# A change to a kernel

A Trainium2 kernel in raw Bass. Each change is traced through the code before it is run; then its result is given, and at the end why.

## The inputs

From the reference program:

~~~python
kernel_name = 'mk_conv_seq_d2_conv_nchw256_r2_7018dc'
~~~

The reference program's inputs, by name, type and shape:

~~~text
x: float32 [4, 128, 32, 32]
L0_conv_W_in1: float32 [512, 128]
L0_conv_conv_w1: float32 [256, 4]
L0_conv_conv_b1: float32 [256]
L0_conv_W_x1: float32 [40, 256]
L0_conv_W_dt1: float32 [256, 8]
L0_conv_b_dt1: float32 [256]
L0_conv_A_log1: float32 [256, 16]
L0_conv_D_skip1: float32 [256]
L0_conv_W_out1: float32 [128, 256]
L0_conv_W_in2: float32 [512, 128]
L0_conv_conv_w2: float32 [256, 4]
L0_conv_conv_b2: float32 [256]
L0_conv_W_x2: float32 [40, 256]
L0_conv_W_dt2: float32 [256, 8]
L0_conv_b_dt2: float32 [256]
L0_conv_A_log2: float32 [256, 16]
L0_conv_D_skip2: float32 [256]
L0_conv_W_out2: float32 [128, 256]
L1_conv_gamma0: float32 [128]
L1_conv_beta0: float32 [128]
L1_conv_w0: float32 [128, 128, 3, 3]
L1_conv_gamma1: float32 [128]
L1_conv_beta1: float32 [128]
L1_conv_w1: float32 [128, 128, 3, 3]
~~~

## The kernel

This version passes the check below. Parts that the changes do not touch are left out, as marked.

~~~python
from contextlib import ExitStack
import concourse.bass as bass
from concourse import mybir
ALU = mybir.AluOpType
ACT = mybir.ActivationFunctionType
AX = mybir.AxisListType
F32 = mybir.dt.float32
BF16 = mybir.dt.bfloat16
F32R = mybir.dt.float32r
NB, C, H, W = 4, 128, 32, 32
HW = H * W
D = C
L = W
E_IN = 2 * D
HALVES = E_IN // 128
NST = 16
RANK = D // 16
VECTORS = 3
KCONV = 4
TOKENS = NB * HW
CHUNK = 512
CSEQ = CHUNK // L
BLOCKS = CHUNK // 128
MAMBAS = 2
CHUNKS_PER_IMAGE = HW // CHUNK
ITEMS_PER_IMAGE = CHUNKS_PER_IMAGE * MAMBAS
ITEMS = NB * ITEMS_PER_IMAGE
LAST = ITEMS * NST
BC = 2 * NST
PARTS = 2
LPAD = KCONV - 1
TAPS = 9
EPS = 1e-5
TILES = NB * 2
# ... lines 35 to 39 left out
PAIRS = 2
# ... lines 41 to 43 left out
TURNED = (1, 3, 6, 7, 10, 13, 14, 15)
PLAIN = tuple(s for s in range(NST) if s not in TURNED)
POOL_C = (0, 1, 2, 3, 7, 8, 10, 12, 14, 15)
DVE_C = tuple(s for s in range(NST) if s not in POOL_C)
B_GROUPS = ((0,), (2,), (4, 5), (8, 9), (11, 12))
# ... lines 49 to 62 left out
PE_DBC = 6
PE_DT = 7
PE_B_TOK = 9
PE_U_TOK = (11, 12)
# ... lines 67 to 70 left out
ACT_B_TOK = 12
ACT_U_TOK = (13, 14)
POOL_U = 8
LATE_SUMS = sum(e < 0 for states in PE_SUMS.values() for e in states)
# ... lines 75 to 81 stand in the diff
LAST_DECAYS = {1: (2, 3), 2: (4, 5), 3: (6,), 4: (7,), 6: (8, 9), 7: (10,), 9: (11, 12), 10: (13,), 12: (14,), 13: (15,)}
LAST_PRODUCTS = {0: (5,), 1: (6,), 3: (7,), 4: (9,), 5: (10,), 7: (12,), 8: (13,), 10: (14,), 12: (15,)}
# ... lines 84 to 90 left out
def ahead(n):
    return LAST - NST + LAST_TURNED[2] if n == LAST - NST + TURNED[2] else n
def is_turned(n):
    return n % NST in (TURNED if n < LAST - NST else LAST_TURNED)
def before_turned(n):
    m = min(n, LAST - NST)
    return before(TURNED, m) + sum(s < n - m for s in LAST_TURNED)
# ... lines 98 to 106 left out
def mamba_conv_kernel(nc, t, out):
    x = t["x"]
    ctx = ExitStack()
    with ctx:
# ... lines 111 to 115 left out
        ident2 = sb("ident2", [128, 64])
        d_diag = [sb(f"d_diag{m}", [128, HALVES, 64]) for m in range(2)]
# ... lines 118 to 125 left out
        XROWS = BC + RANK
# ... lines 127 to 142 left out
        conv_b, b_dt, d_skip = ([vectors[m][:, HALVES * v:HALVES * v + HALVES] for m in range(2)]
# ... lines 144 to 156 left out
        k_raw = [tok[:, n * C * TAPS:(n + 1) * C * TAPS] for n in range(2)]
        k_sign = [tok[:, (4 + n) * C * TAPS // 2:(5 + n) * C * TAPS // 2].bitcast(BF16) for n in range(2)]
# ... lines 159 to 168 left out
        u_tok = sb("u_tok", [128, BLOCKS, E_IN])
        b_tok = [sb(f"b_tok{m}", [128, BLOCKS, NST]) for m in range(2)]
        product = [sb(f"product{j}", [128, BLOCKS, E_IN]) for j in range(PRODUCTS)]
        dbc = sb("dbc", [XROWS, CHUNK])
        wide = sb("wide", [128, len(PLAIN) + NST, CHUNK])
        b_wide, c_wide = wide[:, 0:len(PLAIN), :], wide[:, len(PLAIN):, :]
# ... lines 175 to 182 left out
        nothing = nothing_f.bitcast(F32R)
# ... lines 184 to 191 left out
        banks = ctx.enter_context(nc.psum_tensor("bank", [128, 8, CHUNK], F32))
        bank = [banks[:, i, :] for i in range(8)]
        pair = [banks[:, HALVES * j:HALVES * j + HALVES, :] for j in range(PAIRS)]
        y_sum = banks[:, 4:6, :]
        work = [bank[6], bank[7]]
# ... lines 197 to 205 left out
        load_k = sem("load_k")
# ... lines 207 to 209 left out
        twin_ready = sem("twin_ready")
# ... lines 211 to 213 left out
        k_signed = sem("k_signed")
        k_mm = sem("k_mm")
        k_copied = sem("k_copied")
        k_summed = sem("k_summed")
        k_mean_ready = sem("k_mean_ready")
        setup_mm = sem("setup_mm")
        setup_act = sem("setup_act")
        setup_dve = sem("setup_dve")
# ... lines 222 to 224 left out
        b_tok_mm = sem("b_tok_mm")
# ... lines 226 to 230 left out
        b_tok_ready = sem("b_tok_ready")
        dt_ready = sem("dt_ready")
        u_ready = sem("u_ready")
        dt_far = sem("dt_far")
        u_tok_ready = sem("u_tok_ready")
        product_ready = sem("product_ready")
# ... lines 237 to 239 left out
        b_loaded = [sem(f"b_loaded{q}") for q in range(len(B_GROUPS))]
        c_loaded = [sem(f"c_loaded{q}") for q in range(len(C_GROUPS))]
        plain_decay = sem("plain_decay")
        plain_input = sem("plain_input")
# ... lines 244 to 247 left out
        diag_ready = sem("diag_ready")
# ... lines 249 to 265 left out
        def wait(eng, semaphore, count):
            if count > 0:
                eng.wait_ge(semaphore, count)
# ... lines 269 to 293 left out
        def tile(n):
            return state[:, n % SLOTS, :, :]
        def flat(halves):
            return halves.rearrange("p h n -> p (h n)")
        def over_halves(row):
            return row.unsqueeze(1).to_broadcast([128, HALVES, CHUNK])
# ... lines 300 to 312 left out
        def load_w_x(eng, m):
            w = t[f"L0_conv_W_x{m + 1}"]
            eng.dma_start(w_x_raw[m][0:BC, :], w[RANK:RANK + BC, :]).then_inc(load_small[m], 16)
            eng.dma_start(w_x_raw[m][BC:XROWS, :], w[0:RANK, :]).then_inc(load_small[m], 16)
# ... lines 317 to 320 left out
        def load_w_dt(eng, m):
            eng.wait_ge(zeros, m + 1)
# ... lines 323 to 327 left out
        def load_w_out(eng, m):
            rows = t[f"L0_conv_W_out{m + 1}"].rearrange("c (h i q) -> c i h q", h=HALVES, i=2)
            for i in range(2):
                eng.dma_start(w_out_raw[m][:, 128 * i:128 * i + 128].rearrange("c (h q) -> c h q", h=HALVES),
                              rows[:, i, :, :]).then_inc(load_out[m], 16)
# ... lines 333 to 335 left out
        K_LOADS = 16 * 2
        def tap_groups(m):
            return [("tap", m, [w_tap_raw[m][:, h, k, :] for k in range(KCONV)], 128, (0, 128),
                     w_tap[m][:, h, :, :].rearrange("p k e -> p (k e)")) for h in range(HALVES)]
        def z_group(m):
            return ("z", m, [w_in_raw[m][:, HALVES + h, :] for h in range(HALVES)], 128, (0, 128),
                    w_z[m][:, :, :].rearrange("p i (h q) -> p h i q", h=HALVES))
        def small_groups(m):
            return [("small", m, [vectors_raw[m]], VECTORS * HALVES, (0, 128), vectors[m][:, :]),
                    ("small", m, [w_x_raw[m][:, 128 * h:128 * h + 128] for h in range(HALVES)], XROWS, (0, 128),
                     w_x[m][:, :, :].rearrange("p a e -> p (a e)")),
                    ("small", m, [w_dt_raw[m][:, h, :] for h in range(HALVES)], 128, (BC, XROWS), w_dt[m][BC:, :])]
        def out_group(m):
            return ("out", m, [w_out_raw[m][:, 128 * h:128 * h + 128] for h in range(HALVES)], 128, (0, 128),
                    w_out[m][:, :, :].rearrange("p a e -> p (a e)"))
# ... lines 351 to 376 stand in the diff
            if what == "x":
# ... lines 378 to 384 stand in the diff
            load_w_in(sp, 0)
            load_w_x(sp, 0)
# ... lines 387 to 401 stand in the diff
                    sp.dma_start(beta[n][:, :], t[f"L1_conv_beta{n}"].rearrange("(p a) -> p a", a=1)).then_inc(load_norm, 16)
            def store_rows(k):
                if k >= 2:
                    for q in range(len(B_GROUPS)):
                        sp.wait_ge(b_loaded[q], 16 * (k - 1))
                    for q in range(len(C_GROUPS)):
                        sp.wait_ge(c_loaded[q], 16 * (k - 1))
                sp.wait_ge(dbc_ready, k + 1)
                sp.dma_start(bc_rows[k % 2], dbc[0:BC, :]).then_inc(rows_stored, 16)
                sp.wait_ge(rows_stored, 16 * (k + 1))
            def spread(wide, first, k, row, count, loaded):
                sp.dma_start(wide[:, first:first + count, :].rearrange("p s n -> p (s n)"),
                             bc_rows[k % 2][row:row + count, :].rearrange("s n -> (s n)").unsqueeze(0)
                             .to_broadcast([128, count * CHUNK])).then_inc(loaded, 16)
            def spread_b(k, q):
                states = B_GROUPS[q]
                if k > 0:
                    sp.wait_ge(plain_input, before_plain(NST * (k - 1) + states[-1] + 1))
                spread(b_wide, PLAIN.index(states[0]), k, states[0], len(states), b_loaded[q])
            def spread_c(k, q):
                if k > 0:
                    for s in C_GROUPS[q]:
                        wait_output(sp, NST * (k - 1) + s)
                spread(c_wide, C_GROUPS[q][0], k, NST + C_GROUPS[q][0], len(C_GROUPS[q]), c_loaded[q])
            for k in range(ITEMS):
# ... lines 427 to 442 left out
                if k % ITEMS_PER_IMAGE == ITEMS_PER_IMAGE - 1:
                    b = k // ITEMS_PER_IMAGE
                    sp.wait_ge(z_mm, 2 * (k + 1))
                    sp.dma_start(res[b], x[b].rearrange("c h w -> c (h w)")).then_inc(load_res[b], 16)
            for n in range(TILES):
                sp.wait_ge(y_ready, n + 1)
                b, half = n // 2, n % 2
                sp.dma_start(out[b].rearrange("c h w -> c (h w)")[:, half * CHUNK:(half + 1) * CHUNK],
                             res_half(n)).then_inc(y_stored, 16)
            sp.wait_ge(y_stored, 16 * TILES)
        @block.gpsimd
        def _(pool):
# ... lines 455 to 461 left out
            pool.memset(ident2[:, :], 0.0).then_inc(consts, 1)
            for i in range(2):
                pool.wait_ge(consts, 4)
                if i > 0:
                    pool.wait_ge(twin_ready, i)
                pool.affine_select(out=ident2[:, :], in_=ident2[:, :], compare_op=ALU.not_equal, fill=1.0,
                                   base=-64 * i, pattern=[[-1, 64]], channel_multiplier=1).then_inc(twin_ready, 1)
            def times_b(n):
# ... lines 470 to 476 stand in the diff
                pool.tensor_tensor(tile(n), u[:, :, :], over_halves(b_wide[:, PLAIN.index(s), :]),
                                   ALU.mult).then_inc(plain_input, 1)
            def times_c(n):
# ... lines 480 to 483 left out
                pool.tensor_tensor(tile(n), tile(n), over_halves(c_wide[:, n % NST, :]),
                                   ALU.mult).then_inc(output_pool, 1)
            def prepare(k, s):
# ... lines 487 to 489 left out
                if s == POOL_U:
                    wait(pool, dt_ready, HALVES * (k + 1))
                    wait(pool, xc_ready, 2 * k + 2)
                    wait(pool, u_tok_mm, 2 * k)
                    wait(pool, plain_input, before_plain(NST * k))
                    if k > 0:
                        pool.tensor_tensor(u[:, :, :], dt[m][:, :, :], xc[m][:, :, :], ALU.mult).then_inc(u_ready, 1)
                    wait(pool, u_ready, k + 1)
                    pool.memset(dt[m][:, :, :].rearrange("p h (q l) -> p (h q) l", l=L)[:, :, 0:1],
                                FAR).then_inc(dt_far, 1)
            def pads():
                wait(pool, plain_input, before_plain(LAST))
                for s in range(COVERED):
                    wait_output(pool, LAST - NST + s)
                for part in range(PARTS):
                    pool.memset(parts[part][:, 0:PART:PADDED], 0.0).then_inc(pads_ready, 1)
# ... lines 506 to 508 left out
            for k in range(-1, ITEMS):
                for s in range(NST):
                    n = NST * k + s
                    times_c(n - 1)
                    for b in POOL_B.get(s, ()):
# ... lines 514 to 518 left out
        def _(act):
            def copy(o, i_):
                return act.activation(o, i_, ACT.Copy)
            load_conv_w(act, 0)
            load_x_tokens(act, 0)
# ... lines 524 to 530 stand in the diff
                act.wait_ge(a_exp, m + 1)
                act.wait_ge(zeros, 5)
# ... lines 533 to 549 stand in the diff
                    act.wait_ge(k_mean_ready, 1)
                    act.activation(k_mean_sq[:, :], k_mean[:, :], ACT.Square).then_inc(k_mean_ready, 1)
            def plain_decays(n):
                if n >= LAST or is_turned(n):
                    return
                k, s = n // NST, n % NST
                wait(act, dt_far, k + 1)
                wait_pair_free(act, n)
                for h in range(HALVES):
                    act.activation(pair[n % PAIRS][:, h, :], dt[k % 2][:, h, :], ACT.Exp,
                                   scale=a_neg[k % 2][:, h, s:s + 1]).then_inc(plain_decay, 1)
            def turned_decays(n):
                if n >= LAST:
                    return
                k, s = n // NST, n % NST
                wait(act, dt_far, k + 1)
                wait_slot_free(act, n)
                for h in range(HALVES):
                    act.activation(tile(n)[:, h, :], dt[k % 2][:, h, :], ACT.Exp,
                                   scale=a_neg[k % 2][:, h, s:s + 1]).then_inc(turned_decay, 1)
# ... lines 570 to 574 left out
            def products(n):
                if n >= LAST:
                    return
                k, s = n // NST, n % NST
                j = before_turned(n)
                wait(act, u_tok_ready, 2 * k + 2)
                wait(act, b_tok_ready, k + 1)
                wait(act, turned_input, j - PRODUCTS + 1)
                for blk in range(BLOCKS):
                    act.activation(product[j % PRODUCTS][:, blk, :], u_tok[:, blk, :], ACT.Identity,
                                   scale=b_tok[k % 2][:, blk, s:s + 1]).then_inc(product_ready, 1)
# ... lines 586 to 590 left out
            def prepare(k, s):
# ... lines 592 to 594 left out
                if s == ACT_XC:
                    act.preload_act_table_set("silu_and_others")
                    wait(act, u_ready, k - 1)
                    for h in range(HALVES):
                        wait(act, taps_mm, 2 * k + h + 1)
                        if k == 0:
                            act.wait_ge(*copied(4))
# ... lines 602 to 607 stand in the diff
                    gates(k)
                    act.preload_act_table_set("exp_and_others")
                if s == ACT_DBC:
                    wait(act, dbc_mm, k + 1)
# ... lines 612 to 618 stand in the diff
                        wait(act, dt_mm, 2 * k + h + 1)
# ... lines 620 to 641 stand in the diff
                    if k == ITEMS - 1:
                        for e in LAST_DECAYS.get(s, ()):
                            decays(NST * k + e)
                        for e in LAST_PRODUCTS.get(s, ()):
                            products(NST * k + e)
                        continue
                    for e in ACT_EARLY.get(s, ()):
# ... lines 649 to 667 stand in the diff
            for layer in range(2):
                act.wait_ge(bn_mv, layer + 1)
                if layer == 0:
                    act.activation(bn_tmp[:, 0:1], mv[:, 1:2], ACT.Sqrt, bias=eps[:, 0:1]).then_inc(bn_std, 1)
                else:
                    act.activation(bn_tmp[:, 0:1], mv[:, 1:2], ACT.Sqrt, bias=eps[:, 0:1],
                                   scale=k_mean_sq[:, 0:1]).then_inc(bn_std, 1)
                act.wait_ge(bn_ready, layer + 1)
                def normalized(n, target):
                    src = res_half(n) if layer == 0 else bank[n][:, :]
                    return act.activation(target, by_row(src), ACT.Relu, bias=bn_b[layer][:, 0:1],
                                          scale=bn_a[layer][:, 0:1])
# ... lines 680 to 688 left out
        def _(dve):
            for m in range(2):
                dve.memset(w_dt_raw[m][:, :, 0:BC], 0.0).then_inc(zeros, 1)
# ... lines 692 to 694 left out
            def scale_taps(m):
                dve.wait_ge(load_taps[m], TAP_LOADS)
                for h in range(HALVES):
                    dve.tensor_tensor(w_tap_raw[m][:, h, :, :],
# ... lines 699 to 718 stand in the diff
                                  apply_absolute_value=True).then_inc(k_summed, 1)
# ... lines 720 to 734 stand in the diff
                    wait(dve, turned_decay, HALVES * before_turned(n + 1))
                    wait(dve, turned_input, before_turned(n + 1))
                    decay, source = tile(n), pair[n % PAIRS]
                else:
                    wait(dve, plain_input, before_plain(n + 1))
# ... lines 740 to 742 left out
                dve.tensor_tensor_scan(flat(target), flat(decay), flat(source), 0.0,
                                       ALU.mult, ALU.add).then_inc(scanned, 1)
            def times_c(n):
# ... lines 746 to 750 left out
                dve.tensor_tensor(tile(n), pair[n % PAIRS], over_halves(c_wide[:, s, :]),
                                  ALU.mult).then_inc(output_dve, 1)
            def post(k):
# ... lines 754 to 759 left out
                for h in range(HALVES):
                    dve.tensor_tensor(y_gated[b % 2][:, 2 * m + h, :, rows, :].rearrange("p i c e -> p c i e"),
                                      y_sum[:, h, :].rearrange("p (c i e) -> p c i e", i=4, e=2),
                                      gate[m][:, h, :].rearrange("p (c i e) -> p c i e", i=4, e=2),
                                      ALU.mult).then_inc(gated, 1)
            def add_output(k):
# ... lines 766 to 769 left out
                dst = res[b][:, quarter * CHUNK // 2:(quarter + 1) * CHUNK // 2]
                dve.tensor_tensor(dst, dst, work[0][:, 0:CHUNK // 2], ALU.add).then_inc(res_added, 1)
            def add_last(part, late):
                wait(dve, out_mm, outputs_before(ITEMS) + 2 * late + part + 1)
                if part == 0:
                    dve.wait_ge(load_res[NB - 1], 16)
                dst = res_half(2 * (NB - 1) + part)
                dve.tensor_tensor(dst, dst, work[part], ALU.add).then_inc(res_added, 1)
            def statistics(layer, n):
# ... lines 779 to 781 left out
                else:
                    dve.wait_ge(conv_mm, n + 1)
                    src = bank[n][:, :]
                dve.bn_stats(stats[:, n, :], src).then_inc(stat_done, 1)
            for k in range(-1, ITEMS):
                for s in range(NST):
# ... lines 788 to 801 stand in the diff
                        add_last(AT_EARLY_ADD.index(s), 0)
                    if k == ITEMS - 1 and 0 <= s - AT_STATS < 2:
# ... lines 804 to 809 left out
            for part in range(2):
                add_last(part, 1)
                statistics(0, TILES - 2 + part)
            for layer in range(2):
# ... lines 814 to 821 left out
                if layer == 0:
                    dve.wait_ge(load_norm, 16 * 4)
                    dve.tensor_tensor(bn_a[0][:, :], bn_tmp[:, 1:2], gamma[0][:, :], ALU.mult).then_inc(bn_step, 1)
                else:
                    dve.scalar_tensor_tensor(bn_a[1][:, :], bn_tmp[:, 1:2], k_mean[:, 0:1], gamma[1][:, :],
                                             ALU.mult, ALU.mult).then_inc(bn_step, 1)
                dve.wait_ge(bn_step, q + 2)
                dve.wait_ge(bn_mv, layer + 1)
                dve.tensor_tensor(bn_tmp[:, 2:3], mv[:, 0:1], bn_a[layer][:, :], ALU.mult).then_inc(bn_step, 1)
# ... lines 831 to 839 left out
            for n in range(TILES):
                dst = res_half(n)
                dve.wait_ge(conv_mm, TILES + n + 1)
                dve.scalar_tensor_tensor(dst, bank[n][:, :], k_mean[:, 1:2], dst,
                                         ALU.mult, ALU.add).then_inc(y_ready, 1)
        @block.tensor
        def _(pe):
            def target_half(g):
# ... lines 848 to 854 stand in the diff
                    pe.wait_ge(load_x[X_PIECE[which]], 16)
                if what == "tap":
                    pe.wait_ge(taps_ready, HALVES * which + target_half(g) + 1)
                if what == "z":
                    pe.wait_ge(load_taps[which], TAP_LOADS)
                if what == "small":
                    pe.wait_ge(load_small[which], SMALL_LOADS)
                if what == "out":
                    pe.wait_ge(load_out[which], OUT_LOADS)
                for j, src in enumerate(sources):
                    rows = src.shape[0]
# ... lines 866 to 883 stand in the diff
                    pe.wait_ge(k_summed, 2)
                    pe.matmul(work[0][:, 256:258], ones[:, :], k_abs[:, :]).then_inc(k_mm, 1)
            def by_sequence(psum):
                return psum.rearrange("p (q l) -> p q l", l=L)
            def chunk_of(k, first):
                return x_t[:, k // 2 * CSEQ:(k // 2 + 1) * CSEQ, first:first + L]
            def project(k, part):
                if k >= ITEMS:
                    return
                h, tap = part // KCONV, part % KCONV
                if k == 1 and tap == 0:
                    pe.wait_ge(*copied((8, 9)[h]))
# ... lines 896 to 906 stand in the diff
                    mm.then_inc(taps_mm, 1)
            def turn_input(n):
# ... lines 909 to 911 left out
                wait(pe, product_ready, BLOCKS * (j + 1))
                wait_pair_free(pe, n)
                for blk in range(BLOCKS):
                    for h in range(HALVES):
                        mm = pe.transpose(pair[n % PAIRS][:, h, 128 * blk:128 * blk + 128],
                                          product[j % PRODUCTS][:, blk, 128 * h:128 * h + 128], ident[:, :])
                mm.then_inc(turned_input, 1)
            def sum_quarter(b, h, weights, source, first, last):
                rows = slice(64 * b, 64 * b + 64)
                return pe.matmul(y_sum[64 * h:64 * h + 64, b, :], weights[rows, :], source[rows, h, :],
                                 start=first, stop=last)
            def sum_states(n):
                if n < 0:
                    return
                k, m = n // NST, n // NST % 2
# ... lines 927 to 932 stand in the diff
                        sum_quarter(b, h, d_diag[m][:, h, :], xc[m], True, False)
                wait_output(pe, n)
                for b, h in QUARTERS:
                    mm = sum_quarter(b, h, ident2[:, :], tile(n), False, n % NST == NST - 1)
                mm.then_inc(summed, 1)
# ... lines 938 to 942 left out
            def prepare(k, s):
# ... lines 944 to 948 left out
                if s == PE_DBC:
                    if k > 0:
                        wait(pe, gate_ready, 2 * k + 1)
                    if k == 0:
                        pe.wait_ge(*copied(5))
                    for h in range(HALVES):
                        if k == 0:
                            wait(pe, xc_ready, h + 1)
                        mm = pe.matmul(work[0][0:XROWS, :], w_x[m][:, h, :], xc[m][:, h, :],
                                       start=(h == 0), stop=(h == HALVES - 1))
                    mm.then_inc(dbc_mm, 1)
                if s == PE_DT:
                    wait(pe, dbc_ready, k + 1)
                    if k == 0:
                        pe.wait_ge(*copied(6))
                    for h in range(HALVES):
                        if h == 1:
                            wait(pe, gate_ready, 2 * k + 2)
                        pe.matmul(work[h], w_dt[m][BC:, 128 * h:128 * h + 128], dbc[BC:, :]).then_inc(dt_mm, 1)
# ... lines 968 to 986 stand in the diff
                dy, top = q // 3 - 1, ROWS * (n % 2)
                y0, y1 = max(top, -dy), min(top + ROWS, H - dy)
                return slice(y0 - top, y1 - top), slice(H * (n // 2) + y0 + dy, H * (n // 2) + y1 + dy)
            def shifted(part, q):
                first = 1 + q % 3 - 1
                return parts[part][:, first:first + NB * H * PADDED].bitcast(F32R).rearrange(
                    "p (r w) -> p r w", w=PADDED)
            TAP_ORDER = (4, 0, 1, 2, 3, 5, 6, 7, 8)
            def project_out(b, r, place, mambas=range(MAMBAS)):
                wait(pe, gated, HALVES * (ITEMS_PER_IMAGE * b + ITEMS_PER_IMAGE - MAMBAS + mambas[-1] + 1))
                sources = [HALVES * m + h for m in mambas for h in range(HALVES)]
                for g in sources:
                    mm = pe.matmul(place, y_gated[b % 2][:, g, r // 2, :, r % 2], w_out[g // 2][:, g % 2, :],
                                   start=(g == sources[0]), stop=(g == sources[-1]), skip_group_check=True)
                return mm
            def output_piece(k, i):
                if i == 0 and k < ITEMS - 1:
                    wait(pe, dt_ready, HALVES * (k + 1) + 1)
                mm = project_out(k // ITEMS_PER_IMAGE - 1, 2 * (k % ITEMS_PER_IMAGE) + i,
                                 work[0][:, 128 * i:128 * i + 128])
                if i == 1:
                    mm.then_inc(out_mm, 1)
            def early_piece(r):
                if r == 0:
                    wait(pe, res_added, outputs_before(ITEMS))
                mm = project_out(NB - 1, r, work[r // 4][:, 128 * (r % 4):128 * (r % 4) + 128], range(1))
                if r % 4 == 3:
                    mm.then_inc(out_mm, 1)
            pe.wait_ge(identities, 2)
            pe.wait_ge(zeros, 3)
            for _ in range(WARM_UP):
                pe.transpose(work[1][:, 0:128], ident[:, :], ident[:, :])
            for g in GROUPS_FIRST:
                transposes(g)
            pe.wait_ge(*copied(0))
            pe.wait_ge(*copied(1))
            for part in range(KCONV):
                project(0, part)
            for g in GROUPS_AT_TAPS:
                transposes(g)
            pe.wait_ge(*copied(3))
            project_z(0)
            pe.wait_ge(*copied(2))
            for part in range(KCONV, HALVES * KCONV):
                project(0, part)
            for k in range(-1, ITEMS):
                for s in range(NST):
                    n = NST * k + s
                    if k == 0 and s == 0:
                        pe.wait_ge(twin_ready, 2)
# ... lines 1037 to 1045 stand in the diff
                    else:
                        for e in PE_TURNS.get(s, ()):
                            if NST * k + e >= 0:
                                turn_input(NST * k + e)
                    prepare(k + 1, s)
# ... lines 1051 to 1063 stand in the diff
                            output_piece(k, i)
                    if k == ITEMS - 1 and s == PE_LAST_OUT:
                        output_piece(k, 0)
                        output_piece(k, 1)
# ... lines 1068 to 1077 stand in the diff
            wait(pe, res_added, outputs_before(ITEMS) + 2)
            for h in range(HALVES):
                wait(pe, gated, HALVES * (ITEMS - 1) + h + 1)
                for r in range(8):
                    mm = pe.matmul(work[r // 4][:, 128 * (r % 4):128 * (r % 4) + 128],
                                   y_gated[(NB - 1) % 2][:, HALVES + h, r // 2, :, r % 2], w_out[1][:, h, :],
                                   start=(h == 0 and r % 4 == 0), stop=(h == HALVES - 1), skip_group_check=True)
                    if h == HALVES - 1 and r % 4 == 3:
                        mm.then_inc(out_mm, 1)
            pe.wait_ge(k_exact_ready, 2)
            for _ in range(KEEP_WARM):
                pe.matmul(bank[0], k_exact[0][:, 0, :], weights_flat[:, 0:CHUNK], start=True, stop=True,
                          skip_group_check=True)
            pe.wait_ge(pads_ready, PARTS)
            for layer in range(2):
                if layer == 1:
                    pe.wait_ge(nothing_ready, 1)
                    pe.wait_ge(stat_done, 2 * TILES - 1)
                    for _ in range(KEEP_WARM):
                        mm = pe.matmul(bank[TILES - 2], k_exact[0][:, 0, :], nothing, start=False, stop=True,
                                       skip_group_check=True)
                    mm.then_inc(warm_done, 1)
                for n in range(TILES):
                    for part in range(PARTS):
                        g = TILES * layer + n
                        pe.wait_ge((act_hi, act_lo)[part], g + 1)
                        if layer == 1 and part == 0:
                            pe.wait_ge(act_full, g + 1)
                        for q in TAP_ORDER:
                            if n % 2 == 0 and q == TAP_ORDER[-3]:
                                pe.wait_ge((act_hi, act_lo)[part], g + 2)
                            dst, src = tap_regions(n, q)
                            mm = pe.matmul(by_row(bank[n])[:, dst, :], k_exact[layer][:, q, :],
# ... lines 1111 to 1133 left out
~~~

## The check

Each version is built for the chip and then run in the instruction-level simulator with its race detector on. The run must end, and the outputs must be finite and agree with the reference within bounds. A version can fail by a data race, a semaphore race, a deadlock, NaN or inf, wrong values, a read of memory that it has not written, or a refusal by the build. The simulator fills memory that was never written with NaN and refuses most reads of bytes that still belong to an earlier tile. The race detector takes semaphore waits and drains, with what follows from them, as order. Queue order serves between TensorE's matmuls and transposes, except in the row-tile case below; on another engine it does not order a compute instruction's write after an earlier compute instruction's read, whatever the distance. It also counts as data races, when nothing orders them, two engines on one PSUM bank and 32-partition quadrant, reads included; two matmuls from different row tiles of one tiling mode into one bank and quadrant; and two Pool instructions in which different Q7 cores both read or both write the same 16 partitions, the cores being counted from each operand's start partition. A wait on an engine's compute instruction covers its earlier compute instructions. Most reads of SBUF or PSUM bytes last written under another tensor's name are refused, padding included.

## Change 1, to the kernel above

~~~diff
--- before.py
+++ after.py
@@ -75,7 +75,12 @@
 DVE_POST = 4
 DVE_OUT = 13
 POST_INSIDE = True
-AT_KERNELS = (8, 9, 10)
+AT_KERNELS = (1, 2, 3)
+PE_KERNELS = 8
+ACT_KERNELS = 9
+ACT_RATES = 2
+ACT_THIRD = 2
+ACT_DIAGONAL = 3
 LAST_DVE = (5, 15)
 LAST_POST = 5
 LAST_TURNED = tuple(sorted(TURNED + (4, 5, 9, 12)))
@@ -351,26 +356,44 @@
         def x_group(g):
             return ("x", g, [x_tok[:, 4 * g + a, :] for a in range(4)], 128, (0, 128),
                     x_t[:, g * CSEQ:(g + 1) * CSEQ, LPAD:])
-        GROUPS = [x_group(0), *tap_groups(0), z_group(0), *small_groups(0), out_group(0),
-                  *tap_groups(1), z_group(1), *small_groups(1), out_group(1), *(x_group(g) for g in range(1, TOKENS // CHUNK))]
+        GROUPS = [x_group(0), *tap_groups(0), z_group(0), *small_groups(0), x_group(1), *tap_groups(1),
+                  small_groups(1)[2], z_group(1), *small_groups(1)[:2], out_group(0), out_group(1), *(x_group(g) for g in range(2, TOKENS // CHUNK))]
         NG = len(GROUPS)
-        BY_ACT = (0, 2, 17, 19, 21)
-        GROUPS_FIRST, GROUPS_AT_TAPS, GROUPS_AT_DBC, GROUPS_AT_DT = range(0, 4), range(4, 7), range(7, 8), range(8, 14)
-        GROUPS_AT_B_TOK, GROUPS_AT_U_TOK = range(14, 16), range(16, 18)
-        GROUPS_INSIDE = (range(18, 20), range(20, NG))
-        WEIGHT_GROUPS = NG - (TOKENS // CHUNK - 1)
+        BY_ACT = (0, 2)
+        GROUPS_FIRST, GROUPS_AT_TAPS, GROUPS_AT_DBC = range(0, 4), range(4, 7), range(7, 8)
+        GROUPS_AT_B_TOK, GROUPS_AT_U_TOK, GROUPS_AHEAD = range(8, 11), range(11, 14), range(14, 16)
+        GROUPS_INSIDE = (range(16, 18), range(18, 20), range(20, NG))
+        COPIES_INSIDE = (range(9, 16), range(16, 18), range(18, 20), range(20, NG))
+        WEIGHT_GROUPS = NG - (TOKENS // CHUNK - 2)
         def copied(g):
             mine = [q for q in range(g + 1) if (q in BY_ACT) == (g in BY_ACT)]
             return (setup_act if g in BY_ACT else setup_dve), len(mine)
         X_PIECE = [0, 1] + [2] * (TOKENS // CHUNK - 2)
         QUARTERS = [(0, 0), (1, 1), (0, 1), (1, 0)]
-        EARLY_GROUPS = 16
+        EARLY_GROUPS = 7
+        SHARED = {10: (6, 256), 11: (7, 0), 12: (7, 256), 13: (7, 264), 14: (4, 0), 15: (4, 256)}
+        ALONGSIDE = {11: 13, 12: 13, 14: 15}
         def setup_place(g):
-            return 2 + g % 4 if g < EARLY_GROUPS else 4 + g % 2
+            if g in SHARED:
+                return SHARED[g]
+            if g < EARLY_GROUPS:
+                return 2 + g % 4, 0
+            return 4 + (g % 2 if g < 8 or g > 15 else g - 8), 0
+        def setup_columns(g):
+            first = setup_place(g)[1]
+            return range(first, first + GROUPS[g][3] * len(GROUPS[g][2]))
+        def meet(q, g):
+            a, b = setup_columns(q), setup_columns(g)
+            return setup_place(q)[0] == setup_place(g)[0] and a[0] <= b[-1] and b[0] <= a[-1]
         def z_place(k):
             return bank[0:HALVES] if k == 0 else work
+        def b_tok_place(k):
+            return (work[0] if k == 0 else work[1])[:, 0:BLOCKS * BC]
+        def u_tok_place(k, j):
+            return bank[HALVES + j] if k == 0 else work[1]
         def setup_bank(g):
-            return bank[setup_place(g)]
+            place, first = setup_place(g)
+            return bank[place][:, first:]
         def setup_copy(eng, copy, g, done):
             what, _, sources, cols, (lo, hi), target = GROUPS[g]
             src = setup_bank(g)[lo:hi, 0:cols * len(sources)]
@@ -378,7 +401,7 @@
                 src = src.rearrange("p (q l) -> p q l", l=L)
             if what == "z":
                 src = src.rearrange("p (h i q) -> p h i q", h=HALVES, i=2)
-            eng.wait_ge(setup_mm, g + 1)
+            eng.wait_ge(setup_mm, ALONGSIDE.get(g, g) + 1)
             copy(target, src).then_inc(done, 1)
         @block.sync
         def _(sp):
@@ -387,15 +410,15 @@
             load_x_tokens(sp, 1)
             load_w_in(sp, 1)
             load_conv_w(sp, 1)
+            for n in range(2):
+                sp.dma_start(k_raw[n], t[f"L1_conv_w{n}"].rearrange("o i a b -> o (i a b)")).then_inc(load_k, 16)
             load_x_tokens(sp, 2)
-            load_w_out(sp, 0)
             load_w_x(sp, 1)
             load_vectors(sp, 1)
             load_w_dt(sp, 1)
             load_a_log(sp, 1)
+            load_w_out(sp, 0)
             load_w_out(sp, 1)
-            for n in range(2):
-                sp.dma_start(k_raw[n], t[f"L1_conv_w{n}"].rearrange("o i a b -> o (i a b)")).then_inc(load_k, 16)
             def load_norms():
                 for n in range(2):
                     sp.dma_start(gamma[n][:, :], t[f"L1_conv_gamma{n}"].rearrange("(p a) -> p a", a=1)).then_inc(load_norm, 16)
@@ -470,7 +493,11 @@
                 if n >= LAST or is_turned(n):
                     return
                 k, s = n // NST, n % NST
+                if n == 0:
+                    return
                 wait(pool, u_ready, k + 1)
+                if n == PLAIN[1]:
+                    pool.wait_ge(plain_input, 1)
                 group = next(q for q in range(len(B_GROUPS)) if s in B_GROUPS[q])
                 wait(pool, b_loaded[group], 16 * (k + 1))
                 wait_slot_free(pool, n)
@@ -524,7 +551,7 @@
             load_vectors(act, 0)
             load_w_dt(act, 0)
             load_a_log(act, 0)
-            act.preload_act_table_set("silu_and_others")
+            act.preload_act_table_set("exp_and_others")
             def a_log(m):
                 act.wait_ge(load_a[m], 16)
                 act.activation(a_neg[m][:, :, :], a_neg[m][:, :, :], ACT.Exp).then_inc(a_exp, 1)
@@ -533,17 +560,18 @@
                 act.activation(a_neg[m][:, :, :], a_neg[m][:, :, :], ACT.Identity, bias=least[:, 0:1],
                                scale=-1.0).then_inc(a_ready, 1)
                 act.wait_ge(a_ready, m + 1)
-            def kernels(s):
-                if s == AT_KERNELS[0] - 1:
-                    act.wait_ge(load_k, K_LOADS)
-                    for n in range(2):
-                        act.activation(k_sign[n], k_raw[n], ACT.Sign).then_inc(k_signed, 1)
-                if s in AT_KERNELS[:2]:
-                    n = AT_KERNELS.index(s)
-                    act.wait_ge(k_mm, n + 1)
+            def skip_diagonal():
+                act.wait_ge(twin_ready, 2)
+                act.wait_ge(*copied(12))
+                for h in range(HALVES):
+                    act.activation(d_diag[1][:, h, :], ident2[:, :], ACT.Identity,
+                                   scale=d_skip[1][:, h:h + 1]).then_inc(diag_ready, 1)
+            def kernels(k):
+                n = AT_KERNELS.index(k)
+                act.wait_ge(k_mm, n + 1)
+                if n < 2:
                     copy(k_t[n][:, 0:8, :].rearrange("p a e -> p (a e)"), work[0].bitcast(BF16)).then_inc(k_copied, 1)
-                if s == AT_KERNELS[2]:
-                    act.wait_ge(k_mm, 3)
+                else:
                     for n in range(2):
                         copy(k_t[n][:, 8, :], work[0][:, 64 * n:64 * n + 64].bitcast(BF16)).then_inc(k_copied, 1)
                     act.activation(k_mean[:, :], work[0][:, 256:258], ACT.Copy, scale=1.0 / WCOUNT).then_inc(k_mean_ready, 1)
@@ -602,6 +630,9 @@
                         act.activation(xc[m][:, h, :], work[h], ACT.Silu, bias=conv_b[m][:, h:h + 1]).then_inc(xc_ready, 1)
                         if k == 0 and h == 0:
                             gates(0)
+                            act.wait_ge(load_k, K_LOADS)
+                            for n in range(2):
+                                act.activation(k_sign[n], k_raw[n], ACT.Sign).then_inc(k_signed, 1)
                     if k == 0:
                         act.preload_act_table_set("softplus")
                 if s == ACT_GATE and k > 0:
@@ -612,7 +643,8 @@
                     wait(act, rows_stored, 16 * k)
                     copy(dbc[:, :], work[0][0:XROWS, :]).then_inc(dbc_ready, 1)
                 if s == ACT_DT:
-                    act.preload_act_table_set("softplus")
+                    if k > 0:
+                        act.preload_act_table_set("softplus")
                     wait(act, plain_decay, HALVES * len(PLAIN) * (k - 1))
                     wait(act, turned_decay, HALVES * len(TURNED) * (k - 1))
                     for h in range(HALVES):
@@ -620,22 +652,23 @@
                         act.activation(dt[m][:, h, :], work[h], ACT.Softplus, bias=b_dt[m][:, h:h + 1]).then_inc(dt_ready, 1)
                     act.preload_act_table_set("exp_and_others")
                     if k == 0:
-                        a_log(0)
                         plain_decays(0)
-                        a_log(1)
-                if s == ACT_B_TOK:
-                    wait(act, b_tok_mm, k + 1)
-                    wait(act, product_ready, BLOCKS * len(TURNED) * (k - 1))
-                    copy(b_tok[m][:, :, :], work[1][:, 0:BLOCKS * BC].rearrange(
-                        "p (a n) -> p a n", n=BC)[:, :, 0:NST]).then_inc(b_tok_ready, 1)
                 for j in range(2):
                     if s == ACT_U_TOK[j]:
                         wait(act, u_tok_mm, 2 * k + j + 1)
                         wait(act, product_ready, BLOCKS * len(TURNED) * k)
-                        copy(u_tok[:, 2 * j:2 * j + 2, :].rearrange("p a d -> p (a d)"), work[1]).then_inc(u_tok_ready, 1)
+                        copy(u_tok[:, 2 * j:2 * j + 2, :].rearrange("p a d -> p (a d)"),
+                             u_tok_place(k, j)).then_inc(u_tok_ready, 1)
+                if s == (ACT_B_TOK if k > 0 else ACT_U_TOK[1]):
+                    wait(act, b_tok_mm, k + 1)
+                    if k == 0:
+                        act.wait_ge(setup_mm, 11)
+                    wait(act, product_ready, BLOCKS * len(TURNED) * (k - 1))
+                    copy(b_tok[m][:, :, :], b_tok_place(k).rearrange(
+                        "p (a n) -> p a n", n=BC)[:, :, 0:NST]).then_inc(b_tok_ready, 1)
             for g in BY_ACT:
-                if g < GROUPS_AT_DT[0]:
-                    setup_copy(act, copy, g, setup_act)
+                setup_copy(act, copy, g, setup_act)
+            a_log(0)
             for k in range(-1, ITEMS):
                 for s in range(NST):
                     n = NST * k + s
@@ -649,19 +682,27 @@
                         if NST * k + e >= 0:
                             products(NST * k + e)
                     for e in ACT_DECAYS.get(s, ()):
-                        if NST * k + e > 0:
+                        if NST * k + e > 0 and NST * k + e != PLAIN[1]:
                             plain_decays(NST * k + e)
                     for e in ACT_TURNED.get(s, ()):
-                        if NST * k + e >= 0:
+                        if NST * k + e > TURNED[0]:
                             turned_decays(NST * k + e)
                     prepare(k + 1, s)
-                    if k == 0 and s < 3:
-                        setup_copy(act, copy, BY_ACT[s - 3], setup_act)
+                    if k == 0 and s == ACT_RATES:
+                        a_log(1)
+                    if k == 0 and s == ACT_DIAGONAL:
+                        skip_diagonal()
+                    if k < 0 and s == NST - 1:
+                        turned_decays(TURNED[0])
+                        plain_decays(PLAIN[1])
+                        products(TURNED[1])
+                    if k == 0 and s == ACT_THIRD:
+                        products(TURNED[2])
                     for e in ACT_PRODUCTS.get(s, ()):
-                        if NST * k + e >= 0:
+                        if NST * k + e > TURNED[2]:
                             products(ahead(NST * k + e))
-                    if k == 0:
-                        kernels(s)
+                    if k in AT_KERNELS and s == ACT_KERNELS:
+                        kernels(k)
             wait(act, plain_input, before_plain(LAST))
             for n in range(2):
                 copy(k_exact[n], k_t[n][:, :, :]).then_inc(k_exact_ready, 1)
@@ -699,20 +740,26 @@
                                       w_in_raw[m][:, h, :].unsqueeze(1).to_broadcast([128, KCONV, 128]),
                                       conv_w[m][:, h, :].unsqueeze(2).to_broadcast([128, KCONV, 128]),
                                       ALU.mult).then_inc(taps_ready, 1)
-            def skip_diagonal(m):
+            def skip_diagonal():
                 dve.wait_ge(twin_ready, 2)
-                dve.wait_ge(*copied(4 if m == 0 else 11))
+                dve.wait_ge(*copied(4))
                 for h in range(HALVES):
-                    dve.tensor_scalar(d_diag[m][:, h, :], ident2[:, :], d_skip[m][:, h:h + 1], None,
+                    dve.tensor_scalar(d_diag[0][:, h, :], ident2[:, :], d_skip[0][:, h:h + 1], None,
                                       ALU.mult).then_inc(diag_ready, 1)
             def copies(groups):
                 for g in groups:
+                    if g == 10:
+                        dve.wait_ge(b_tok_ready, 1)
                     if g not in BY_ACT:
                         setup_copy(dve, dve.tensor_copy, g, setup_dve)
             def first_u():
                 dve.wait_ge(xc_ready, 2)
                 dve.wait_ge(dt_ready, HALVES)
                 dve.tensor_tensor(u[:, :, :], dt[0][:, :, :], xc[0][:, :, :], ALU.mult).then_inc(u_ready, 1)
+            def first_input():
+                dve.wait_ge(b_loaded[0], 16)
+                dve.wait_ge(u_ready, 1)
+                dve.tensor_tensor(tile(0), u[:, :, :], over_halves(b_wide[:, 0, :]), ALU.mult).then_inc(plain_input, 1)
             def magnitudes(n):
                 dve.wait_ge(load_k, K_LOADS)
                 dve.tensor_reduce(k_abs[:, n:n + 1], k_raw[n], AX.X, ALU.add,
@@ -720,15 +767,14 @@
             scale_taps(0)
             copies(GROUPS_FIRST)
             copies(GROUPS_AT_TAPS)
-            skip_diagonal(0)
+            skip_diagonal()
             scale_taps(1)
-            copies(GROUPS_AT_DBC)
             magnitudes(0)
             magnitudes(1)
+            copies(GROUPS_AT_DBC)
             first_u()
-            copies(GROUPS_AT_DT)
-            skip_diagonal(1)
-            copies(GROUPS_AT_B_TOK)
+            copies(GROUPS_AT_B_TOK[:1])
+            first_input()
             def scan(n):
                 s = n % NST
                 if is_turned(n):
@@ -788,14 +834,14 @@
                     n = NST * k + s
                     if k > 0 and s == DVE_POST and not POST_INSIDE:
                         post(k - 1)
-                    if k == 0 and s < 3:
-                        setup_copy(dve, dve.tensor_copy, 16 + 2 * s, setup_dve)
                     if k >= 0:
                         scan(n)
                     if k > 0 and s == (LAST_POST if k == ITEMS - 1 else DVE_POST) and POST_INSIDE:
                         post(k - 1)
                     if k >= 0:
                         times_c(n)
+                    if k == 0 and s < len(COPIES_INSIDE):
+                        copies(COPIES_INSIDE[s])
                     if k >= ITEMS_PER_IMAGE and s == (DVE_LAST_OUT if k == ITEMS - 1 else DVE_OUT):
                         add_output(k)
                     if k == ITEMS - 1 and s in AT_EARLY_ADD:
@@ -848,7 +894,7 @@
                 return sum(GROUPS[q][:2] == GROUPS[g][:2] for q in range(g))
             def transposes(g):
                 what, which, sources, cols, _, _ = GROUPS[g]
-                there = [q for q in range(g) if setup_place(q) == setup_place(g)]
+                there = [q for q in range(g) if meet(q, g)]
                 if there:
                     pe.wait_ge(*copied(there[-1]))
                 if what == "x":
@@ -866,18 +912,16 @@
                     mm = pe.transpose(setup_bank(g)[0:src.shape[1], cols * j:cols * j + rows], src,
                                       ident[0:rows, 0:rows])
                 mm.then_inc(setup_mm, 1)
-            def kernels(s):
-                if s == AT_KERNELS[0]:
-                    pe.wait_ge(dt_ready, HALVES + 1)
-                    pe.wait_ge(k_signed, 2)
-                if s in AT_KERNELS[1:]:
-                    pe.wait_ge(k_copied, s - AT_KERNELS[0])
-                if s in AT_KERNELS[:2]:
-                    taps = k_sign[AT_KERNELS.index(s)].rearrange("p (i q) -> p q i", q=TAPS)
+            def kernels(k):
+                i = AT_KERNELS.index(k)
+                pe.wait_ge(k_signed, 2)
+                pe.wait_ge(dt_ready, HALVES * (k + 1) + 1)
+                if i < 2:
+                    taps = k_sign[i].rearrange("p (i q) -> p q i", q=TAPS)
                     for q in range(8):
                         mm = pe.transpose(work[0][:, 64 * q:64 * q + 64].bitcast(BF16), taps[:, q, :], ident16[:, :])
                     mm.then_inc(k_mm, 1)
-                if s == AT_KERNELS[2]:
+                else:
                     for n in range(2):
                         taps = k_sign[n].rearrange("p (i q) -> p q i", q=TAPS)
                         pe.transpose(work[0][:, 64 * n:64 * n + 64].bitcast(BF16), taps[:, 8, :], ident16[:, :])
@@ -896,11 +940,17 @@
                 if part == 0:
                     wait(pe, dt_ready, HALVES * (k - 1) + 1)
                     wait(pe, res_added, outputs_before(k - 1))
-                    if k == 2:
-                        pe.wait_ge(k_copied, 4)
+                    if k == 1:
+                        pe.wait_ge(b_tok_ready, 1)
+                        pe.wait_ge(*copied(10))
+                    if k - 2 in AT_KERNELS:
+                        pe.wait_ge(k_copied, (1, 2, 4)[AT_KERNELS.index(k - 2)])
+                    if k - 2 == AT_KERNELS[2]:
                         pe.wait_ge(k_mean_ready, 1)
                 if part == KCONV:
                     wait(pe, u_tok_ready, 2 * k)
+                    if k == 1:
+                        pe.wait_ge(*copied(13))
                 mm = pe.matmul(by_sequence(work[h]), w_tap[k % 2][:, h, tap, :], chunk_of(k, tap),
                                start=(tap == 0), stop=(tap == KCONV - 1))
                 if tap == KCONV - 1:
@@ -927,6 +977,8 @@
                 if n % NST == 0:
                     wait(pe, gated, HALVES * k)
                     wait(pe, xc_ready, 2 * k + 2)
+                    if k == 0:
+                        pe.wait_ge(*copied(NG - 1))
                     if k < 2:
                         pe.wait_ge(diag_ready, HALVES * (m + 1))
                     for b, h in QUARTERS:
@@ -968,19 +1020,20 @@
                 if s == PE_B_TOK:
                     wait(pe, dt_ready, HALVES * (k + 1))
                     for blk in range(BLOCKS):
-                        mm = pe.transpose(work[1][:, BC * blk:BC * blk + BC], dbc[0:BC, 128 * blk:128 * blk + 128],
+                        mm = pe.transpose(b_tok_place(k)[:, BC * blk:BC * blk + BC], dbc[0:BC, 128 * blk:128 * blk + 128],
                                           ident[0:BC, 0:BC])
                     mm.then_inc(b_tok_mm, 1)
                 for j in range(2):
                     if s == PE_U_TOK[j]:
                         if j == 0:
                             wait(pe, u_ready, k + 1)
-                            wait(pe, b_tok_ready, k + 1)
-                        else:
+                            if k > 0:
+                                wait(pe, b_tok_ready, k + 1)
+                        elif k > 0:
                             wait(pe, u_tok_ready, 2 * k + 1)
                         for i in range(2):
                             for h in range(HALVES):
-                                mm = pe.transpose(work[1][:, E_IN * i + 128 * h:E_IN * i + 128 * h + 128],
+                                mm = pe.transpose(u_tok_place(k, j)[:, E_IN * i + 128 * h:E_IN * i + 128 * h + 128],
                                                   u[:, h, 128 * (2 * j + i):128 * (2 * j + i) + 128], ident[:, :])
                         mm.then_inc(u_tok_mm, 1)
             def tap_regions(n, q):
@@ -1037,9 +1090,9 @@
                         pe.wait_ge(consts, 4)
                     if k < 0 and s == NST - 1:
                         pe.wait_ge(*copied(EARLY_GROUPS - 1))
-                    if k == 0 and s == 3:
-                        pe.wait_ge(*copied(NG - 2))
-                        pe.wait_ge(*copied(NG - 1))
+                    if k < 0 and s == NST - 1:
+                        for g in GROUPS_AHEAD:
+                            transposes(g)
                     if k == ITEMS - 1:
                         if s + 2 in LAST_TURNED:
                             turn_input(NST * k + s + 2)
@@ -1051,13 +1104,19 @@
                     for e in PE_SUMS.get(s, ()):
                         sum_states(NST * k + e)
                     if k < 0:
-                        for slot, groups in ((PE_DBC, GROUPS_AT_DBC), (PE_DT, GROUPS_AT_DT),
-                                             (PE_B_TOK, GROUPS_AT_B_TOK), (PE_U_TOK[1], GROUPS_AT_U_TOK)):
+                        for slot, groups in ((PE_DBC, GROUPS_AT_DBC), (PE_B_TOK, GROUPS_AT_B_TOK), (PE_U_TOK[1], GROUPS_AT_U_TOK)):
                             if s == slot:
                                 for g in groups:
                                     transposes(g)
-                    if k == 0 and s < 2:
-                        for g in GROUPS_INSIDE[s]:
+                    if k == 0 and s == 0:
+                        for g in GROUPS_INSIDE[0]:
+                            transposes(g)
+                        for part in range(KCONV):
+                            project(1, part)
+                        for g in GROUPS_INSIDE[1]:
+                            transposes(g)
+                    if k == 0 and s == 1:
+                        for g in GROUPS_INSIDE[2]:
                             transposes(g)
                     if ITEMS_PER_IMAGE <= k < ITEMS - 1:
                         for i in PE_OUT.get(s, ()):
@@ -1068,10 +1127,10 @@
                     if k == ITEMS - 1 and s in AT_EARLY_OUT:
                         for r in range(2):
                             early_piece(2 * AT_EARLY_OUT.index(s) + r)
-                    if k == 0:
-                        kernels(s)
+                    if k in AT_KERNELS and s == PE_KERNELS:
+                        kernels(k)
                     for ahead, part in PE_TAPS.get(s, ()):
-                        if k + ahead > 0:
+                        if k + ahead > 1 or (k == 0 and part >= KCONV):
                             project(k + ahead, part)
             for n in range(LAST - LATE_SUMS, LAST):
                 sum_states(n)
~~~

### Trace

1. The diff, hunk by hunk.
- Constants: `AT_KERNELS` now lists items 1, 2, 3; new slots `PE_KERNELS`, `ACT_KERNELS`, `ACT_RATES`, `ACT_THIRD`, `ACT_DIAGONAL`.
- `GROUPS` reordered; `BY_ACT = (0, 2)`; `SHARED` packs groups 10 to 15 into banks 6, 7, 4; new `meet`, `b_tok_place`, `u_tok_place`.
- `setup_copy` waits for `setup_mm` through `ALONGSIDE`.
- SP: `k_raw` loads earlier, `load_w_out(sp, 0)` later.
- Pool `times_b`: state 0 dropped, new `plain_input` wait.
- ScalarE: `a_log(0)` before the loop, `skip_diagonal` for `d_diag[1]`, `Sign` moved, `b_tok` copy moved, first decays and products moved.
- VectorE: `first_input` writes `tile(0)`; all copies from group 3 on; `COPIES_INSIDE`.
- TensorE: `there` by `meet`; `kernels(k)` per item; waits in `project` and `sum_states`; transposes into banks 6, 2, 3 for item 0; `GROUPS_AHEAD`, `GROUPS_INSIDE`, early `project(1, ...)`.

2. Group numbering, NG = 22: 0 x0, 1-2 tap0, 3 z0, 4-6 small0, 7 x1, 8-9 tap1, 10 w_dt1, 11 z1, 12 vectors1, 13 w_x1, 14 out0, 15 out1, 16-21 x2 to x7. `copied(g)` for g ≥ 3 is `(setup_dve, g - 1)`. VectorE copies 1, 3, 4, 5, 6, 7, 8, then 9 to 21 in ascending order, so the count matches. `copied(12)` names vectors1, the source of `d_skip[1]`, as `skip_diagonal` needs.

3. Places as bank and columns: g0 2; g1 3; g2 4; g3 5 [0,256); g4 2 [0,6); g5 3 [0,80); g6 4 [0,256); g7 5 [0,512); g8 4 [0,512); g9 5 [0,512); g10 6 [256,512); g11 7 [0,256); g12 7 [256,262); g13 7 [264,344); g14 4 [0,256); g15 4 [256,512); g16, 18, 20 in 4; g17, 19, 21 in 5. All fit within 512 columns.

4. Predecessor waits in banks 4 and 5. g7 waits `copied(3)`, g8 `copied(6)`, g9 `copied(7)`, g14 and g15 `copied(8)`, g16 `copied(15)`, g17 `copied(9)`, g18 `copied(16)`, g20 `copied(18)`, g21 `copied(19)`. The Trainium skill, page "PSUM — Partial Sum Buffer", says two engines collide on one bank and quadrant even at disjoint columns. Could the copy of g14 run while TensorE writes g15? `ALONGSIDE` gives `14: 15`, so it waits for `setup_mm` 16, the end of g15. `copied(15)` covers VectorE's earlier copy of g14 for g16.

5. Bank 7 at start. g11, g12, g13 have no `there`. The earlier reader of `work[1]` is ScalarE's Softplus for h = 1, and TensorE passed `wait(pe, dt_ready, HALVES * (k + 1))` at slot 9, before slot 12. Copies 11 and 12 wait for `setup_mm` 14. The next writer, `project(1, 4)`, waits `copied(13)`.

6. Bank 6 at start. At slot 9 TensorE writes `b_tok_place(0)` = columns [0,128), then g10 at [256,512). ScalarE reads after `b_tok_mm` 1 and `act.wait_ge(setup_mm, 11)`, which covers g10. VectorE reads g10 after `dve.wait_ge(b_tok_ready, 1)`, so the two readers are apart. `project(1, 0)` waits for `b_tok_ready` 1 and `copied(10)` before it overwrites the bank.

7. Banks 2 and 3 as `u_tok_place(0, j)`. The last readers are VectorE's copies of g4 and g5. TensorE passed `copied(5)` at `PE_DBC`, which covers both. These banks are also `pair[1]`. TensorE's `turn_input(1)` waits for `product_ready` 4, which follows `wait(act, u_tok_ready, 2)`, so both ScalarE reads have ended. State 1 is turned, so the first writer of `pair[1]` is this one. `plain_decays(0)` and `plain_decays(2)` use `pair[0]`, behind `wait_pair_free`, whose body is left out.

8. Deadlock at start? TensorE, slot 9: g8 needs copy 6, g9 needs copy 7 (needs only `setup_mm` 8, from slot 6), g10 needs its loads. VectorE then runs `first_u`, copy 8, `first_input`. Slot 11 needs `u_ready` 1, met. Slot 15 needs `copied(8)`, met. VectorE at k = 0, s = 0 runs `scan(0)`, `times_c(0)`, then copies 9 to 15, needing `b_tok_ready` 1 and `setup_mm` 16, neither of which depends on those copies. TensorE at s = 0 writes g16, g17, projects, then g18 waits `copied(16)`, issued by VectorE after `scan(1)`. `scan(1)` needs `turn_input(1)` to stand before g18 in TensorE's order. `PE_TURNS` is left out; the turns of a slot precede the `GROUPS_INSIDE` code in the printed loop.

9. The same question for g20 and g21 at s = 1: they wait on copies issued after `scan(2)`, a plain state fed by Pool and by `plain_decays(PLAIN[1])`, issued at k = -1, s = 15. That call may wait for `scan(0)`; `products(3)` follows it and feeds `turn_input(3)`, no cycle. `sum_states(0)` waits `copied(21)`, issued after `scan(3)`, which needs `turn_input(3)` ahead of the first sum. `PE_SUMS`, `PE_TURNS` and `SLOTS` are left out.

10. Product order. The explicit calls give states 3 (k = -1, s = 15) and 6 (k = 0, s = 2); `ACT_PRODUCTS` keeps e > 6. State 1 must come through `ACT_EARLY` or the unprinted lines, before `prepare(k + 1, s)` in its slot, and after `ACT_U_TOK[1]` = 14; slot 15 satisfies both. The table is left out.

11. `plain_input` now has two producers. VectorE's `first_input` gives 1; Pool waits `plain_input` ≥ 1 before state 2, so its increments follow and each count has one meaning. `first_input` reads `u` after `u_ready` 1 and `b_wide[:, 0, :]` after `b_loaded[0]` 16, all operands in SBUF from partition 0. Later writers of `u` and `b_wide` wait on `plain_input` counts that include it.

12. `diag_ready` also has two producers. ScalarE's pair follows `copied(12)`, a VectorE count later than VectorE's `skip_diagonal`, so values 1-2 precede 3-4.

13. `a_log(0)` ends in `act.wait_ge(a_ready, 1)` before any decay. `a_log(1)` at k = 0, s = 2 precedes decays of item 1, which wait for `dt_far` 2, raised at `POOL_U` of item 0. It waits on `zeros` 5, produced by lines left out.

14. `kernels(k)` at slot 8 of items 1 to 3 writes `work[0]` after `dt_ready` 2(k+1)+1, ScalarE's read of `work[0]` for item k+1. ScalarE copies at slot 9 after `k_mm`. The next writer named, `project(k + 2, 0)`, waits `k_copied` 1, 2, 4 for k + 2 = 3, 4, 5, plus `k_mean_ready`. `output_piece` uses `work[0]` only from k = 4. The removed waits on `k_copied` between kernel steps are carried by those `project` waits, one item apart. `k_abs` has `k_summed` 2.

15. `x_t` chunks: `project(1, ·)` reads chunk 0. `project(2, ·)` reads g7's target; TensorE passed `copied(7)` at g9. Chunks 2 to 7 are covered by `copied(NG - 1)`. `w_x[1]`, `w_z[1]`, `w_dt[1]`, `w_out` are covered by `copied(15)` at g16. ScalarE's `conv_b[1]` read follows `copied(12)` or `taps_mm`. `k_sign` and `k_raw` alias `tok`; what `x_tok` occupies is left out, and the earlier load and `Sign` depend on that layout. The offsets, 0 to 2304 and 2304 to 3456, are disjoint from each other.

16. Weighing. No printed line shows an unordered pair, an ambiguous count or a cycle. The riskiest new access is the shared use of bank 6 by TensorE, ScalarE and VectorE, closed by `act.wait_ge(setup_mm, 11)`, `dve.wait_ge(b_tok_ready, 1)` and `pe.wait_ge(*copied(10))`. The open points are the unprinted slot tables (steps 8 to 10), where a deadlock could hide, and `wait_pair_free`. The forecast is a pass.

Verdict before the run: it passes the check (chance of passing: 66 in 100).

### Result

The version passed the check. It also gave the right result on a Trainium2 chip.

## Why change 1 passed

A near version failed with a data race:

~~~text
PsumBankConflict: PSUM bank conflict (core 0): Activation READ(bank) and the earlier PE WRITE(bank) both use PSUM bank 6, partitions 0-31, and nothing orders them: the earlier instruction is PE instruction #78 and engine Activation is only synchronized with PE instructions through #73.
Prior Instruction I-5984 :  PE Matmult out=[dt.float32@bank_set+3456:[[4096, 40], [1, 128]]] in=[dt.float32@ident_set:[[128, 128], [1, 128]], dt.float32@state_set+8408:[[9216, 128], [1, 40]]] start_tensor_calc=True stop_tensor_calc=True is_transpose=True tile_size=(128, 64) tile_position=(0, 0)  update:S[setup_mm]++1
[cut]
~~~

From that version to this one (the hunks that bear on the fault; 6 others are left out):

~~~diff
--- before.py
+++ after.py
@@ -357,6 +357,6 @@
             return ("x", g, [x_tok[:, 4 * g + a, :] for a in range(4)], 128, (0, 128),
                     x_t[:, g * CSEQ:(g + 1) * CSEQ, LPAD:])
-        GROUPS = [x_group(0), *tap_groups(0), z_group(0), *small_groups(0), x_group(1), *tap_groups(1), z_group(1),
-                  *small_groups(1), out_group(0), out_group(1), *(x_group(g) for g in range(2, TOKENS // CHUNK))]
+        GROUPS = [x_group(0), *tap_groups(0), z_group(0), *small_groups(0), x_group(1), *tap_groups(1),
+                  small_groups(1)[2], z_group(1), *small_groups(1)[:2], out_group(0), out_group(1), *(x_group(g) for g in range(2, TOKENS // CHUNK))]
         NG = len(GROUPS)
         BY_ACT = (0, 2)
@@ -372,5 +372,6 @@
         QUARTERS = [(0, 0), (1, 1), (0, 1), (1, 0)]
         EARLY_GROUPS = 7
-        SHARED = {10: (7, 0), 11: (7, 256), 12: (7, 264), 13: (6, 256), 14: (4, 0), 15: (4, 256)}
+        SHARED = {10: (6, 256), 11: (7, 0), 12: (7, 256), 13: (7, 264), 14: (4, 0), 15: (4, 256)}
+        ALONGSIDE = {11: 13, 12: 13, 14: 15}
         def setup_place(g):
             if g in SHARED:
@@ -661,4 +662,6 @@
                 if s == (ACT_B_TOK if k > 0 else ACT_U_TOK[1]):
                     wait(act, b_tok_mm, k + 1)
+                    if k == 0:
+                        act.wait_ge(setup_mm, 11)
                     wait(act, product_ready, BLOCKS * len(TURNED) * (k - 1))
                     copy(b_tok[m][:, :, :], b_tok_place(k).rearrange(
@@ -746,4 +749,6 @@
             def copies(groups):
                 for g in groups:
+                    if g == 10:
+                        dve.wait_ge(b_tok_ready, 1)
                     if g not in BY_ACT:
                         setup_copy(dve, dve.tensor_copy, g, setup_dve)
~~~

The weakest place is bank 6 at item 0. It holds `b_tok_place(0)` in columns [0,128) and the `w_dt[1]` group in [256,512). The check and the Trainium skill, page "PSUM — Partial Sum Buffer", agree on the rule: two engines on one bank and quadrant conflict even at disjoint columns. `meet` compares only setup groups with each other, and `b_tok_place(0)` is not one, so it does not order them.

The message's write I-5984 starts at 3456 = 6·512 + 384, spans 40 partitions and raises `setup_mm`. It is the second transpose of that group. In the near version the group was `13: (6, 256)`, issued after the `u_tok` transposes. The ScalarE reader is likely the `b_tok` copy, whose latest TensorE wait was `u_tok_mm` 2. Groups 11, 12 and 13 add 1 + 2 + 2 transposes after it, which matches the gap from #73 to #78.

This version makes the group `10: (6, 256)`, issued at `PE_B_TOK`, ahead of the `u_tok` transposes. The `u_tok_mm` 2 wait now covers it, and `act.wait_ge(setup_mm, 11)` names it directly; a version without that wait was not run. `dve.wait_ge(b_tok_ready, 1)` then keeps VectorE's copy of group 10 behind ScalarE's read. In the earlier kernel the `b_tok` copy read `work[1]`, and setup groups stayed in banks 2 to 5.

The trace in hindsight. Step 6 decided it: it placed group 10 and `b_tok_place(0)` in bank 6 and found the waits among the three engines, and step 16 ranked that access riskiest. It credited `act.wait_ge(setup_mm, 11)` alone, without noting that ScalarE's preceding wait for `u_tok_mm` 2 already covers group 10 in the new order. Steps 7 to 10, 13 and 15 rested on left-out lines: `wait_pair_free`, `PE_TURNS`, `PE_SUMS`, `ACT_EARLY`, the producers of `zeros`, and the layout of `tok`. The passing run settles those doubts for this build: no deadlock, no reported race, no refused read.

To carry over. When a change packs several results into one PSUM bank at different columns, list every TensorE write to that bank in issue order, and check that each reader's latest TensorE wait lies past every write that could overlap the read. Check also that readers on two engines are ordered against each other.
